# A change to a kernel

A Trainium2 kernel in raw Bass. Each change is traced through the code before it is run; then its result is given, and at the end why.

## The inputs

From the reference program:

~~~python
kernel_name = 'mk_decoder_preln_d1_seqx_r4_5e4649'
~~~

The reference program's inputs, by name, type and shape:

~~~text
x: float32 [4, 512, 512]
itok_BxS_13_99985: int32 [4, 512]
ctx_2048: float32 [4, 512, 512]
L0_attn_g_norm: float32 [512]
L0_attn_Wq: float32 [512, 2048]
L0_attn_Wkv: float32 [512, 256]
L0_attn_Wout: float32 [2048, 512]
L0_attn_g_out: float32 [512]
L0_ffn_w1: float32 [2048, 512]
L0_ffn_w2: float32 [512, 2048]
~~~

## The kernel

This version passes the check below. Parts that the changes do not touch are left out, as marked.

~~~python
import math
from contextlib import ExitStack
import numpy as np
import concourse.bass as bass
from concourse import mybir
F32 = mybir.dt.float32
F16 = mybir.dt.float16
BF16 = mybir.dt.bfloat16
I32 = mybir.dt.int32
U32 = mybir.dt.uint32
ALU = mybir.AluOpType
ACT = mybir.ActivationFunctionType
AX = mybir.AxisListType
P = 128
B, N, D = 4, 512, 512
HEADS, DH = 16, 128
DC = D // P
NT = N // P
TILES = B * NT
# ... lines 20 to 25 left out
ROW = D + 2
EPS = 1e-5
WS = 64.0
# ... lines 29 to 32 left out
def decoder_layer(nc, x, ids, ctx_w, g_norm, Wq, Wkv, Wout, g_out, w1, w2, out):
# ... lines 34 to 38 left out
    with stack:
# ... lines 40 to 46 left out
        OTA = sb("OTA", [P, TILES * ROW], F32)
# ... lines 48 to 57 left out
        V = sb("V", [P, 2, NT, 260], F16)
# ... lines 59 to 62 left out
        GO = sb("GO", [P, D], F32)
# ... lines 64 to 68 left out
        gws = sb("gws", [P, DC], F32)
# ... lines 70 to 72 left out
        mv = sb("mv", [P, NT, 2], F32)
        rs = sb("rs", [P, NT], F32)
        rst = sb("rst", [P, NT], F32)
# ... lines 76 to 81 left out
        rd = sb("rd", [P, 2, NT], F32)
# ... lines 83 to 98 left out
        OT = OTA[:, 0:8192].bitcast(F16)
# ... lines 100 to 105 left out
        X = OTA[:, :].rearrange("p (t n) -> p t n", n=ROW)
# ... lines 107 to 132 left out
        wq_in = sems("wq_in0", "wq_in1", "wq_in2", "wq_in3")
# ... lines 134 to 139 left out
        (kt, g_in, go_in, ids_in, wkv_in, ctx_in, ctx_out, h_out) = sems(
            "kt", "g_in", "go_in", "ids_in", "wkv_in", "ctx_in", "ctx_out", "h_out")
        (consts, pool_seq, dve_seq, setup, small_ps, pos_ready) = sems(
            "consts", "pool_seq", "dve_seq", "setup", "small_ps", "pos_ready")
        (wkv_hi, wkv_lo, wq_hi, wq_lo, wo_lo) = sems("wkv_hi", "wkv_lo", "wq_hi", "wq_lo", "wo_lo")
# ... lines 145 to 176 left out
        def xs(k):
            return P32[:, k * D:(k + 1) * D] if k < NT else XSR[:, k % 2, :]
        def xhl(k):
            return P16[:, 4096 + k * 1024:4096 + (k + 1) * 1024] if k < NT else XHLR[:, k % 2, :]
# ... lines 181 to 197 left out
        def wq_w(s, c, q):
            a = (s * DC + c) * HEADS * DH + q * 512
            return WQA[:, a:a + 512]
        def ot_block(b, h, s, t):
            r = s * NT + t
# ... lines 203 to 225 left out
        def prep_at(g, lag):
            b, r = divmod(g - lag, HEADS)
            return (b + 1) * NT + r // 2 if r % 2 == 0 and r < 8 and 0 <= b < B - 1 else None
# ... lines 229 to 257 left out
        def _(sp):
            def load_x(k):
                if k >= NT:
                    if k % 4 < 2:
                        sp.wait_ge(k_lo, 2 * (k // NT))
                        sp.wait_ge(v_lo, 2 * (k // NT))
                    else:
                        sp.wait_ge(x_lo, k - 1)
                sp.dma_start(xs(k), x_p[k]).then_inc(x_in[k % 4], 16)
            def turn_x(k):
                b, t = divmod(k, NT)
# ... lines 269 to 275 left out
            def turn_k(b):
                sp.wait_ge(k_lo, 2 * b + 2)
                if b >= 2:
                    sp.wait_ge(s_ps, 2 * HEADS * (b - 1))
                sp.dma_start_transpose(KT[:, b % 2, :].rearrange("p (a n) -> p a n", n=P), KTOK[:, :]
                                       ).then_inc(kt, 16)
            def turn_q(u):
                grp, t = divmod(u, NT)
# ... lines 284 to 318 left out
                a = 1024 + (p % 2) * 512
                sp.dma_start(SIDE[:, a:a + 512], lanes[p // HEADS][p % HEADS]).then_inc(sum_in[p % 2], 16)
            def load_ctx(p):
                if p == 0:
                    sp.wait_ge(wo_lo, HEADS - 1)
                else:
                    sp.wait_ge(ctx_lo, p)
                sp.dma_start(SIDE[:, 0:512], ctx_p[p]).then_inc(ctx_in, 16)
            def store_ctx(p):
                sp.wait_ge(ctx_lo, p + 1)
                sp.dma_start(ctx_split[p * P:(p + 1) * P, :], CO).then_inc(ctx_out, 16)
            def load_tern(p):
                if p >= 3:
                    sp.wait_ge(tern_b, p - 2)
                elif p == 1:
                    sp.wait_ge(ctx_out, HEADS * 16)
                elif p == 0:
                    sp.wait_ge(ctx_lo, HEADS)
                elif p == 2:
                    sp.wait_ge(w_abs, 2 * HEADS)
                sp.dma_start(SIDE[:, (p % 3) * 512:(p % 3) * 512 + 512], lanes[p // HEADS][p % HEADS]
                             ).then_inc(tern_in[p % 3], 16)
            def store_tern(p):
                sp.wait_ge(tern_b, p + 1)
                dst = (w1_tern, w2t_p)[p // HEADS]
                h = p % HEADS
                sp.dma_start(dst[h * P:(h + 1) * P, :], TO[:, p % 2, :]).then_inc(tern_out[p % 2], 16)
            def load_row(k):
                if k >= 2:
# ... lines 348 to 369 stand in the diff
            turn_q(4)
            for g in range(STEPS):
                b, h = divmod(g, HEADS)
                if h == 14 and b + 1 < B:
                    turn_k(b + 1)
                if HEADS <= g - 1 < 2 * HEADS:
                    store_ctx(g - 1 - HEADS)
                if b == 1:
                    load_ctx(h)
                if prep_at(g, 4) is not None:
                    turn_x(prep_at(g, 4))
                if prep_at(g, 0) is not None:
                    load_x(prep_at(g, 0))
                if out_at(g, -1) is not None:
                    load_row(out_at(g, -1))
                if 0 <= g - 4 - 2 * HEADS:
                    store_tern(g - 4 - 2 * HEADS)
                if b == 0 and 1 <= h < HEADS - 1:
                    load_wout(h + 1)
                for p in piece_at(g + 1):
                    load_sum(p)
                if g == 8:
                    sp.dma_start(idi[:, :], ids.rearrange("b (t p) -> p (b t)", p=P),
                                 allow_slow_non_contiguous=True).then_inc(ids_in, 16)
                if g + 5 < STEPS:
                    turn_q(g + 5)
                if g >= 1:
                    turn_o(g - 1)
                if g >= 2 * HEADS:
# ... lines 399 to 432 left out
            def turn_rows(t):
# ... lines 434 to 436 left out
                elif t == 3:
# ... lines 438 to 481 left out
                if 6 <= j < 10:
                    a = (j - 6) * 128
                    sp.dma_start_transpose(w2t[:, :, a:a + 128], w2_tern[a:a + 128, :]).then_inc(w2t_in, 16)
        @block.tensor
        def _(pe):
            def keys_values(n):
                b, j = divmod(n, 2)
                bank = kvbank(n)
                for i in range(2):
                    t = 2 * j + i
                    pe.wait_ge(xt[t], 16 * (b + 1))
                    if n >= 2 and i == 0:
                        pe.wait_ge(p_exp, 2 * (HEADS * (b - 1) + 11 + j) + 1)
                    for c in range(DC):
                        lh = [XT[b % 2][:, (s * DC + c) * N + t * P:(s * DC + c) * N + (t + 1) * P]
                              for s in range(2)]
                        rh = [WKV[:, (s * DC + c) * 256:(s * DC + c + 1) * 256] for s in range(2)]
                        if n == 0 and i == 0:
                            pe.wait_ge(wkv_lo, c + 1)
                        last = split_products(bank[:, i * 256:(i + 1) * 256], lh[0], lh[1], rh[0], rh[1],
                                              c == 0, c == DC - 1)
                last.then_inc(kv_ps, 1)
            def queries(u):
                grp, t = divmod(u, NT)
                b, q = divmod(grp, 4)
                if u < 4:
                    p, i = divmod(u, 2)
                    for tt in range(2):
                        a = (2 * i + tt) * P
# ... lines 511 to 526 stand in the diff
                elif 6 <= u < 20:
                    pe.wait_ge(q_lo, u - 3 if u < 8 else u - 1)
                elif u >= 20:
                    pe.wait_ge(q_lo, u if u > 20 else 19)
# ... lines 531 to 536 stand in the diff
            def scores(g):
                b, h = divmod(g, HEADS)
                grp, hh = divmod(g, 4)
                if h == 0:
                    pe.wait_ge(kt, 16 * (b + 1))
                if grp == 0 and hh % 2 == 0:
                    pe.wait_ge(qt[hh], 16)
                    pe.wait_ge(qt[hh + 1], 16)
                elif hh == 0:
                    for t in range(NT):
                        pe.wait_ge(qt[t], 16 * (grp + 1))
                for half in range(2):
                    if g >= 1:
                        pe.wait_ge(p_exp, 2 * (g - 1) + half + 1)
                    if half == 0 and kv_at(g - 1) is not None:
                        pe.wait_ge(kv_f, kv_at(g - 1) - 1)
                    if grp == 0:
                        qr = [QT0[:, hh // 2, :, s, :, hh % 2, :] for s in range(2)]
                    else:
                        qr = [QT[grp % 2][:, (4 * s + hh) * N:(4 * s + hh + 1) * N] for s in range(2)]
                    for j in (2 * half, 2 * half + 1):
                        last = split_products(
                            S[:, j * 512:(j + 1) * 512], KT[:, b % 2, j * P:(j + 1) * P],
                            KT[:, b % 2, N + j * P:N + (j + 1) * P], qr[0], qr[1], True, True)
                    last.then_inc(s_ps, 1)
            def values(g):
                b = g // HEADS
                pe.wait_ge(p_lo, 2 * g + 2)
                if g % HEADS == 0:
                    pe.wait_ge(v_lo, 2 * b + 2)
                for t in range(NT):
                    if t % 2 == 0 and g >= 1:
                        pe.wait_ge(o_lo, 2 * (g - 1) + t // 2 + 1)
                    elif t % 2 == 0:
                        pe.wait_ge(q_lo, 5 + t // 2)
                    o = o_half(t // 2)[:, t % 2, :]
                    for j in range(NT):
# ... lines 574 to 578 left out
                        last = nc.tensor.matmul(o, pl(g)[:, a:a + P], V[:, b % 2, j, 0:129], start=False,
                                                stop=j == NT - 1)
                    if t % 2:
                        last.then_inc(o_ps, 1)
            def outputs(n):
                b, s = divmod(n, HEADS)
                t, q = divmod(s, 4)
                k = b * NT + t
# ... lines 587 to 590 left out
                if q == 0:
# ... lines 592 to 595 left out
                    elif k == 12:
                        pe.wait_ge(q_lo, STEPS)
                    elif k > 12:
# ... lines 599 to 672 left out
            def down(j):
# ... lines 674 to 677 left out
                elif j >= 2:
# ... lines 679 to 708 left out
            def output(t):
# ... lines 710 to 716 left out
                elif t >= 1:
# ... lines 718 to 743 left out
            for part in range(2):
                nc.tensor.matmul((QB, OUTB)[part][:, :], same[:, :], HT[:, 2048 + part * 512:2560 + part * 512],
                                 start=True, stop=False)
            busy_wide(4)
            for part in range(2):
                pe.wait_ge((h_hi, h_lo)[part], TILES)
                for c in range(DC):
                    last = nc.tensor.matmul(placed(part, c), HR[:, (part * DC + c) * P:(part * DC + c + 1) * P],
                                            OH[:, 0:2 * P], start=False, stop=c % 2 == 1)
                last.then_inc(s_ps, 1)
                for c in range(DC):
                    last = nc.tensor.matmul((QB, OUTB)[part][:, c * P:(c + 1) * P],
                                            HR[:, (part * DC + c) * P:(part * DC + c + 1) * P],
                                            OH[:, 2 * P:3 * P], start=False, stop=c == DC - 1)
                last.then_inc(s_ps, 1)
            for j in range(MIX):
                if j < TILES:
                    pe.wait_ge(ht_in[j % 4], (j // 4 + 1) * 16)
                if j < PAIRS:
                    up(j)
                if 3 <= j < PAIRS:
                    down(j - 3)
                if j == PAIRS:
                    for i in range(PAIRS - 3, PAIRS):
                        down(i)
                if tile_at(j, 9) is not None:
                    hidden(j - 9)
                if tile_at(j, 11) is not None:
                    output(j - 11)
# ... lines 773 to 783 stand in the diff
                    act.wait_ge(xt[(k - 2) % 4], 16 * ((k - 2) // 4 + 1))
                nc.scalar.activation(xhl(k)[:, 0:D], xs(k), ACT.Copy).then_inc(x_hi, 1)
            def kv_copy(n):
                act.wait_ge(kv_ps, n + 1)
                act.wait_ge(x_lo, NT * (n // 2 + 1))
                nc.scalar.activation(kvf(n), kvbank(n), ACT.Copy).then_inc(kv_f, 1)
            def key_squares(n):
                if n < 2:
                    act.wait_ge(kv_ps, n + 1)
                else:
                    act.wait_ge(kv_f, n - 1)
                if n >= 1:
                    act.wait_ge(k_sq, n)
                if n >= 2:
                    act.wait_ge(k_rn, n - 1)
                for i in range(2):
                    last = nc.scalar.activation(junk[:, D + i * P:D + (i + 1) * P], kvf(n)[:, i * 256:i * 256 + P],
                                                ACT.Square, scale=1.0 / WS, accum_out=ks[:, n % 2, i:i + 1])
                last.then_inc(k_sq, 1)
            def value_high(n):
                b, j = divmod(n, 2)
                if b >= 2:
                    act.wait_ge(o_ps, 2 * HEADS * (b - 1))
                nc.scalar.activation(V[:, b % 2, 2 * j:2 * j + 2, 0:128],
                                     kvf(n).rearrange("p (a n) -> p a n", n=256)[:, :, 128:256], ACT.Copy
                                     ).then_inc(v_hi, 1)
            def key_high(n):
                b, j = divmod(n, 2)
                act.wait_ge(k_rn, n + 1)
                if b >= 1 and j == 0:
                    act.wait_ge(kt, 16 * b)
                for i in range(2):
                    t = 2 * j + i
                    last = nc.scalar.activation(KTOK[:, t * P:(t + 1) * P], kvf(n)[:, i * 256:i * 256 + P],
                                                ACT.Copy, scale=rk[:, n % 2, i:i + 1])
                last.then_inc(k_hi, 1)
            def query_squares(u):
# ... lines 821 to 825 left out
                for i in range(4):
                    last = nc.scalar.activation(junk[:, i * P:(i + 1) * P], qbank(u)[:, i * P:(i + 1) * P],
                                                ACT.Square, scale=16.0 / WS, accum_out=qs[:, u % 2, i:i + 1])
                last.then_inc(q_sq, 1)
            def query_high(u):
# ... lines 831 to 833 left out
                for i in range(4):
                    last = nc.scalar.activation(qtok(u)[:, i * P:(i + 1) * P], qbank(u)[:, i * P:(i + 1) * P],
                                                ACT.Copy, scale=rn[:, u % 2, i:i + 1])
# ... lines 837 to 843 left out
            def head_high(g):
# ... lines 845 to 848 left out
                for t in range(NT):
                    if t % 2 == 0:
                        act.wait_ge(o_rd, 2 * g + t // 2 + 1)
                    last = nc.scalar.activation(OTOK[:, g % 2, t * P:(t + 1) * P], o_tile(t), ACT.Copy,
                                                scale=rd[:, g % 2, t:t + 1])
                    if t % 2:
                        last.then_inc(o_hi, 1)
            def out_copy(k):
# ... lines 857 to 860 left out
                    act.wait_ge(h_lo, k - 1)
                nc.scalar.activation(OS[:, k % 2, :], outbank(k), ACT.Copy).then_inc(out_cp, 1)
            def h_high(k):
                act.wait_ge(h_f, k + 1)
                act.wait_ge(h_out, 16 * (k + 1))
                nc.scalar.activation(HR[:, 0:D], OS[:, k % 2, :], ACT.Copy).then_inc(h_hi, 1)
            def weight_sum(p):
                act.wait_ge(sum_in[p % 2], (p // 2 + 1) * 16)
                a = 1024 + (p % 2) * 512
                nc.scalar.activation(SIDE[:, a:a + 512], SIDE[:, a:a + 512], ACT.Abs,
                                     accum_out=wsum[:, p:p + 1]).then_inc(w_abs, 1)
            def ctx_high(p):
                act.wait_ge(ctx_in, (p + 1) * 16)
                if p == 0:
                    act.wait_ge(wo_lo, HEADS)
                else:
                    act.wait_ge(ctx_out, p * 16)
                nc.scalar.activation(CO[:, 0:D], SIDE[:, 0:512], ACT.Copy, scale=WS).then_inc(ctx_hi, 1)
            def tern_scale(p):
                act.wait_ge(tern_in[p % 3], (p // 3 + 1) * 16)
                if p == 0:
                    act.wait_ge(w_set, 1)
                a = (p % 3) * 512
                w = 4 + p // HEADS
                nc.scalar.activation(SIDE[:, a:a + 512], SIDE[:, a:a + 512], ACT.Identity, bias=magic,
                                     scale=wsc[:, w:w + 1]).then_inc(tern_a, 1)
            def tern_low(p):
                act.wait_ge(tern_c, p + 1)
                if p >= 2:
# ... lines 890 to 899 stand in the diff
                                     scale=gws[:, c:c + 1]).then_inc(wkv_hi, 1)
            nc.scalar.preload_act_table_set("natural_log_exp_and_others")
            act.wait_ge(consts, 1)
            for k in range(3):
                input_high(k)
            act.wait_ge(wkv_in, 16)
            act.wait_ge(setup, 1)
# ... lines 907 to 920 stand in the diff
            query_squares(1)
            query_high(0)
            query_high(1)
            query_squares(2)
            query_squares(3)
            query_high(2)
            query_high(3)
            query_squares(4)
            for g in range(STEPS):
                b, h = divmod(g, HEADS)
                if out_at(g, 0) is not None:
                    out_copy(out_at(g, 0))
                if g >= 1 and g + 5 < STEPS:
                    query_squares(g + 5)
                for half in range(2):
                    exponentials(g, half)
                if g == 0:
                    query_high(4)
                    query_squares(5)
                if g + 5 < STEPS:
                    query_high(g + 5)
                if prep_at(g, 3) is not None:
                    input_high(prep_at(g, 3))
                if out_at(g, 3) is not None:
                    h_high(out_at(g, 3))
                if g >= 1:
                    head_high(g - 1)
                if kv_at(g) is not None:
# ... lines 949 to 954 left out
                if 1 <= g < 1 + DC:
                    query_weight(3, g - 1)
# ... lines 957 to 972 left out
            def input_norm(t):
# ... lines 974 to 976 left out
                nc.scalar.activation(XSR[:, t % 2, :], X[:, t, 0:D], ACT.Identity, bias=fst[:, t % 2:t % 2 + 1],
                                     scale=fst[:, 2 + t % 2:3 + t % 2]).then_inc(fx, 1)
            def input_round(t):
                act.wait_ge(f127, t + 1)
                nc.scalar.activation(XSR[:, t % 2, :], XSR[:, t % 2, :], ACT.Identity, bias=magic,
                                     scale=fst[:, 6 + t % 2:7 + t % 2]).then_inc(fround, 1)
# ... lines 983 to 985 left out
                nc.scalar.activation(XQ[:, t % 2, :], XSR[:, t % 2, :], ACT.Copy, bias=-MAGIC).then_inc(xq, 1)
            def placed_high(t):
                act.wait_ge(s_ps, 2 * STEPS + 1 + t // 2)
                nc.scalar.activation(ht_part(0, t), placed_tile(0, t), ACT.Copy).then_inc(h_hi, 1)
            def gated_silu(j):
# ... lines 991 to 993 left out
                nc.scalar.activation(SIL[j % 2], O[:, (j % 2) * 512:(j % 2 + 1) * 512], ACT.Silu,
                                     scale=1.0 / WS).then_inc(silu, 1)
            def gated_high(j):
# ... lines 997 to 999 left out
                nc.scalar.activation(GHL[j % 2][:, 0:F].bitcast(BF16), GU[j % 2], ACT.Copy
                                     ).then_inc(gu_hi, 1)
            def hidden_gelu(t, half):
# ... lines 1003 to 1006 left out
                for i, cols in enumerate(gelu_parts(t, half)):
                    act.wait_ge(hid_ps[half], t + 1 + i)
                    nc.scalar.activation(H32[t % 2][:, cols], S[:, cols], ACT.Gelu, scale=fs1[:, t:t + 1]
                                         ).then_inc(gelu[half], 1)
            def hidden_whole(t):
                if t >= 2:
                    act.wait_ge(hqt[t % 2], (t // 2) * 16)
                for i, cols in enumerate(hid_parts(t)):
                    act.wait_ge(hid_round, t + 1 + i)
                    nc.scalar.activation(HIDQ[t % 2][:, cols], H32[t % 2][:, cols], ACT.Copy, bias=-MAGIC
# ... lines 1017 to 1044 left out
            nc.scalar.activation(HQT[1][:, 1024:2048], S[:, 1024:2048], ACT.Copy).then_inc(hqt_l, 1)
        @block.vector
        def _(dve):
            seq = [0]
            def link(ins):
                seq[0] += 1
                ins.then_inc(dve_seq, 1)
                dve.wait_ge(dve_seq, seq[0])
# ... lines 1053 to 1065 left out
            def routing_places():
                tmp = sc[:, 32:48]
                dve.wait_ge(small_ps, 2)
                rank, tot = sc[:, 64:128], sc[:, 128:192]
                link(nc.vector.tensor_copy(tot, OUTB[:, 64:128]))
                link(nc.vector.tensor_tensor_scan(sc[:, 192:256], sc[:, 256:320], tot, 0.0, ALU.mult,
                                                  ALU.add))
                first = sc[:, 192:256]
                link(nc.vector.tensor_tensor(first, first, tot, ALU.subtract))
                link(nc.vector.tensor_tensor(rank, OUTB[:, 0:64], first, ALU.add))
                link(nc.vector.tensor_tensor(rank, rank, scm[:, :], ALU.mult))
                link(nc.vector.tensor_reduce(tmp, rank.rearrange("p (e t) -> p t e", e=E), axis=AX.X,
                                             op=ALU.add))
                link(nc.vector.tensor_scalar(OH[:, :], sc[:, 512:512 + 3 * P], tmp[:, TILES - 1:TILES], None,
                                             ALU.is_equal))
                nc.vector.tensor_copy(posu[:, :], tmp).then_inc(pos_ready, 1)
            def routing_pairs():
                ek = sc[:, 400:400 + PAIRS]
                link(nc.vector.memset(ek, 0.0))
                for e in range(1, E):
                    link(nc.vector.tensor_scalar(sc[:, 340:355], sc[:, 320:335],
                                                 sc[:, 192 + e * TILES:193 + e * TILES], None, ALU.is_le))
                    link(nc.vector.tensor_reduce(sc[:, 360:361], sc[:, 340:355], axis=AX.X, op=ALU.add))
                    link(nc.vector.tensor_scalar(sc[:, 361:362], sc[:, 360:361], float(e), None, ALU.add))
                    link(nc.vector.tensor_scalar(sc[:, 440:440 + PAIRS], sc[:, 370:370 + PAIRS],
                                                 sc[:, 361:362], None, ALU.is_ge))
                    link(nc.vector.tensor_tensor(ek, ek, sc[:, 440:440 + PAIRS], ALU.add))
                link(nc.vector.tensor_copy(pair_e[:, :], ek))
                link(nc.vector.tensor_copy(table[:, 0:PAIRS], ek))
                link(nc.vector.tensor_tensor(sc[:, 440:440 + PAIRS], sc[:, 370:370 + PAIRS], ek,
                                             ALU.subtract))
# ... lines 1097 to 1111 stand in the diff
                    dve.wait_ge(x_mv, k)
                link(nc.vector.bn_stats(st6[:, 0, :], xs(k)))
                nc.vector.bn_aggr(mv[:, k % 4, :], st6[:, 0, :]).then_inc(x_mv, 1)
            def input_norm(k):
                dve.wait_ge(x_rs, k + 1)
                nc.vector.tensor_scalar(xs(k), xs(k), mv[:, k % 4, 0:1], rs[:, k % 4:k % 4 + 1], ALU.subtract,
                                        ALU.mult).then_inc(x_n, 1)
            def input_low(k):
                dve.wait_ge(x_hi, k + 1)
                nc.vector.tensor_tensor(xhl(k)[:, D:2 * D], xs(k), xhl(k)[:, 0:D], ALU.subtract
                                        ).then_inc(x_lo, 1)
            def value_low(n):
                b, j = divmod(n, 2)
                dve.wait_ge(v_hi, n + 1)
                nc.vector.tensor_tensor(V[:, b % 2, 2 * j:2 * j + 2, 130:258],
                                        kvf(n).rearrange("p (a n) -> p a n", n=256)[:, :, 128:256],
                                        V[:, b % 2, 2 * j:2 * j + 2, 0:128], ALU.subtract).then_inc(v_lo, 1)
            def key_low(n):
                b, j = divmod(n, 2)
                dve.wait_ge(k_hi, n + 1)
                if n < 2:
                    dve.wait_ge(v_hi, n + 1)
                for i in range(2):
                    t = 2 * j + i
                    last = nc.vector.scalar_tensor_tensor(
                        KTOK[:, N + t * P:N + (t + 1) * P], kvf(n)[:, i * 256:i * 256 + P],
                        rk[:, n % 2, i:i + 1], KTOK[:, t * P:(t + 1) * P], ALU.mult, ALU.subtract)
                last.then_inc(k_lo, 1)
            def query_low(u):
                dve.wait_ge(q_hi, u + 1)
                for i in range(4):
                    last = nc.vector.scalar_tensor_tensor(
                        qtok(u)[:, 512 + i * P:512 + (i + 1) * P], qbank(u)[:, i * P:(i + 1) * P],
                        rn[:, u % 2, i:i + 1], qtok(u)[:, i * P:(i + 1) * P], ALU.mult, ALU.subtract)
                last.then_inc(q_lo, 1)
            def probabilities(g, half):
# ... lines 1148 to 1150 left out
                elif g == 1:
# ... lines 1152 to 1162 left out
            def head_low(g, bank):
                dve.wait_ge(o_hi, 2 * g + bank + 1)
                for t in (2 * bank, 2 * bank + 1):
                    last = nc.vector.scalar_tensor_tensor(
                        OTOK[:, g % 2, 512 + t * P:512 + (t + 1) * P], o_tile(t), rd[:, g % 2, t:t + 1],
                        OTOK[:, g % 2, t * P:(t + 1) * P], ALU.mult, ALU.subtract)
# ... lines 1169 to 1178 left out
            def out_rows(k):
                src, row = OS[:, k % 2, :], ROWB[:, k % 2, 0:D]
                if k == 0:
                    dve.wait_ge(go_in, 16)
# ... lines 1183 to 1186 left out
                nc.vector.scalar_tensor_tensor(src, src if k < 12 else outbank(k), mvo[:, k % 2, 0:1], GO[:, :],
                                               ALU.subtract, ALU.mult).then_inc(o_n, 1)
                dve.wait_ge(o_rs, k + 1)
                dve.wait_ge(o_n, k + 1)
                nc.vector.scalar_tensor_tensor(row, src, rso[:, k % 2, 0:1], row, ALU.mult, ALU.add
# ... lines 1192 to 1197 left out
            def h_norm(k):
                dve.wait_ge(h_rs, k + 1)
                nc.vector.tensor_scalar(OS[:, k % 2, :], ROWB[:, k % 2, 0:D], mvo[:, k % 2, 2:3],
                                        rso[:, k % 2, 1:2], ALU.subtract, ALU.mult).then_inc(h_f, 1)
# ... lines 1202 to 1209 left out
            def ctx_low(p):
                dve.wait_ge(ctx_hi, p + 1)
                nc.vector.scalar_tensor_tensor(CO[:, D:2 * D], SIDE[:, 0:512], WS, CO[:, 0:D], ALU.mult,
# ... lines 1213 to 1218 left out
            def weight_scales():
                dve.wait_ge(w_abs, 2 * HEADS)
                nc.vector.tensor_reduce(wsc[:, 0:2], wsum[:, :].rearrange("p (w h) -> p w h", w=2), axis=AX.X,
                                        op=ALU.add).then_inc(w_scale, 1)
            def weight_scales_set():
                dve.wait_ge(small_ps, 3)
                link(nc.vector.tensor_scalar(wsc[:, 2:4], OUTB[:, 0:2], 1.0 / (HID * D), EPS, ALU.mult,
                                             ALU.max))
                link(nc.vector.tensor_scalar(wsc[:, 6:8], wsc[:, 2:4], 1.0 / 127.0, None, ALU.mult))
                nc.vector.reciprocal(wsc[:, 4:6], wsc[:, 2:4]).then_inc(w_set, 1)
            input_stats(0)
            input_stats(1)
            input_norm(0)
            input_stats(2)
            input_norm(1)
            dve.wait_ge(small_ps, 1)
            nc.vector.tensor_scalar(gws[:, :], QB[:, 0:DC], WS, None, ALU.mult).then_inc(setup, 1)
            input_low(0)
            input_stats(3)
            input_norm(2)
            input_low(1)
            input_low(2)
            input_norm(3)
            dve.wait_ge(setup, 1)
            for c in range(DC):
                dve.wait_ge(wkv_hi, c + 1)
                weight_low(WKV[:, (DC + c) * 256:(DC + c + 1) * 256],
                           P16[:, 0:2048].bitcast(F32)[:, c * 256:(c + 1) * 256],
                           WKV[:, c * 256:(c + 1) * 256], c).then_inc(wkv_lo, 1)
# ... lines 1248 to 1271 stand in the diff
                if HEADS <= g - 1 < 2 * HEADS:
                    ctx_low(g - 1 - HEADS)
                if g == HEADS:
                    routing_places()
                if kv_at(g - 2) is not None:
                    key_low(kv_at(g - 2))
                probabilities(g, 0)
                if g == 2 * HEADS:
# ... lines 1280 to 1285 stand in the diff
                    head_sums(g - 1, 1)
# ... lines 1287 to 1292 stand in the diff
                    head_low(g - 1, 1)
                if kv_at(g - 1) is not None:
                    value_low(kv_at(g - 1))
                if prep_at(g, 3) is not None:
                    input_low(prep_at(g, 3))
                if prep_at(g, 2) is not None:
                    input_norm(prep_at(g, 2))
                if prep_at(g, 1) is not None:
                    input_stats(prep_at(g, 1))
                if out_at(g, 3) is not None:
                    h_low(out_at(g, 3))
                if out_at(g, 2) is not None:
                    h_norm(out_at(g, 2))
                if out_at(g, 1) is not None:
# ... lines 1307 to 1315 stand in the diff
                    routing_counts()
                if g == HEADS + 1:
                    routing_pairs()
                if g == 2 * HEADS - 1:
                    weight_scales()
                if g >= 2 * HEADS + 2:
                    tern_clip(g - 2 * HEADS - 2)
            head_sums(STEPS - 1, 0)
            head_sums(STEPS - 1, 1)
            out_stats(11)
            head_low(STEPS - 1, 0)
            head_low(STEPS - 1, 1)
            tern_clip(2 * HEADS - 2)
            out_rows(11)
            tern_clip(2 * HEADS - 1)
            h_norm(11)
            h_low(11)
            for k in range(12, TILES):
                out_stats(k)
                out_rows(k)
                h_norm(k)
                last_high(k)
                h_low(k)
            def placed_low(t):
                dve.wait_ge(s_ps, 2 * STEPS + 3 + t // 2)
                nc.vector.tensor_copy(ht_part(1, t), placed_tile(1, t)).then_inc(h_lo, 1)
            def gated(j):
                dve.wait_ge(silu, j + 1)
                if j >= 2:
                    dve.wait_ge(gu_lo, j - 1)
                nc.vector.scalar_tensor_tensor(GU[j % 2], O[:, (j % 2) * 512:(j % 2 + 1) * 512], GS / WS,
                                               SIL[j % 2], ALU.mult, ALU.mult).then_inc(gu, 1)
# ... lines 1348 to 1351 left out
            def expert_sum(j):
# ... lines 1353 to 1357 left out
                nc.vector.tensor_scalar(
                    fst[:, 8:9], X[:, bass.ds(tile, 1), D:D + 1].rearrange("p a d -> p (a d)"),
                    pair_e[:, j:j + 1], 1.0 / (GS * WS), ALU.is_equal, ALU.mult).then_inc(mask, 1)
# ... lines 1361 to 1363 left out
                nc.vector.scalar_tensor_tensor(row, ybank(j), fst[:, 8:9], row, ALU.mult, ALU.add
# ... lines 1365 to 1371 left out
            def tile_scale(t):
# ... lines 1373 to 1379 left out
                nc.vector.tensor_scalar(q, fst[:, 10:11], 127.0, None, ALU.mult).then_inc(f127, 1)
            def hidden_scale(t):
# ... lines 1382 to 1403 left out
                nc.vector.tensor_scalar(q, fst[:, 13:14], 127.0, None, ALU.mult).then_inc(hid_127, 1)
                dve.wait_ge(hid_127, t + 1)
                for cols in hid_parts(t):
                    nc.vector.tensor_scalar(H32[t % 2][:, cols], H32[t % 2][:, cols], q, MAGIC, ALU.mult, ALU.add
# ... lines 1408 to 1413 left out
            def residual(t):
# ... lines 1415 to 1417 left out
                nc.vector.scalar_tensor_tensor(row, y2bank(t), fst[:, 20 + t % 4:21 + t % 4], row,
                                               ALU.mult, ALU.add).then_inc(x4, 1)
# ... lines 1420 to 1450 left out
        def _(pool):
            seq = [1]
            def link(ins):
                seq[0] += 1
                ins.then_inc(pool_seq, 1)
                pool.wait_ge(pool_seq, seq[0])
# ... lines 1457 to 1477 left out
            def input_rstd(k):
                i = k % 4
                pool.wait_ge(x_mv, k + 1)
                link(nc.gpsimd.tensor_scalar(rst[:, i:i + 1], mv[:, i, 1:2], 1.0 + EPS, EPS * EPS, ALU.mult,
# ... lines 1482 to 1484 left out
            def key_norm(n):
# ... lines 1486 to 1489 left out
                link(nc.gpsimd.tensor_scalar(kst[:, s, :], ks[:, s, :], 256.0, 256e-12, ALU.mult, ALU.add))
                nc.gpsimd.tensor_tensor(rk[:, s, :], kst[:, s, :], half4[:, 0:2], ALU.pow).then_inc(k_rn, 1)
            def query_norm(u):
# ... lines 1493 to 1496 left out
                link(nc.gpsimd.tensor_scalar(qst[:, s, :], qs[:, s, :], 1.0, 1e-12, ALU.mult, ALU.add))
                nc.gpsimd.tensor_tensor(rn[:, s, :], qst[:, s, :], half4[:, :], ALU.pow).then_inc(q_rn, 1)
            def wout_parts(h):
                pool.wait_ge(wo_in[h % 2], (h // 2 + 1) * 16)
                a, w = h * 2 * D, SIDE[:, (h % 2) * 512:(h % 2) * 512 + 512]
                link(nc.gpsimd.tensor_scalar(w, w, WS, None, ALU.mult))
                link(nc.gpsimd.tensor_copy(WOA[:, a:a + D], w))
                nc.gpsimd.tensor_tensor(WOA[:, a + D:a + 2 * D], w, WOA[:, a:a + D], ALU.subtract
                                        ).then_inc(wo_lo, 1)
            def out_rstd(k, col, ready, eps, done):
                s = k % 2
                pool.wait_ge(ready, k + 1)
                link(nc.gpsimd.tensor_scalar(rsot[:, s, col:col + 1], mvo[:, s, 2 * col + 1:2 * col + 2], 1.0,
                                             eps, ALU.mult, ALU.add))
                nc.gpsimd.tensor_tensor(rso[:, s, col:col + 1], rsot[:, s, col:col + 1], half4[:, 0:1],
                                        ALU.pow).then_inc(done, 1)
            def place(k):
                return bass.IndirectOffsetOnAxis(ap=posu[:, k:k + 1], axis=0)
            def scatter_row(k):
                if k == 0:
                    pool.wait_ge(pos_ready, 1)
                pool.wait_ge(x2, k + 1)
                pool.wait_ge(row_id, k + 1)
                nc.gpsimd.indirect_dma_start(sorted_rows, place(k), ROWB[:, k % 2, :], None
                                             ).then_inc(row_out[k % 2], 16)
            def scatter_zeros():
                link(nc.gpsimd.memset(HR[:, :], 0.0))
                pool.wait_ge(pos_ready, 1)
                nc.gpsimd.indirect_dma_start(sorted_h, place(TILES - 1), HR[:, :], None).then_inc(h_out, 16)
            def scatter_h(k):
                if k == TILES - 1:
                    for t in range(3):
                        pool.wait_ge(ht_in[t], 16)
                pool.wait_ge(h_lo, k + 1)
# ... lines 1531 to 1537 stand in the diff
                query_norm(u)
            wout_parts(0)
            for g in range(STEPS):
                if g + 5 < STEPS:
                    query_norm(g + 5)
                if kv_at(g - 1) is not None:
                    key_norm(kv_at(g - 1))
                if prep_at(g, 2) is not None:
# ... lines 1546 to 1551 stand in the diff
                    out_rstd(out_at(g, 2), 1, h_mv, EPS, h_rs)
                if out_at(g, 2) is not None:
                    scatter_row(out_at(g, 2))
                if out_at(g, 4) is not None:
                    scatter_h(out_at(g, 4))
                if g == HEADS + 2:
                    scatter_zeros()
            scatter_h(10)
            for k in range(11, TILES):
                out_rstd(k, 0, o_mv, OUT_EPS, o_rs)
                out_rstd(k, 1, h_mv, EPS, h_rs)
                if k < TILES - 1:
                    scatter_row(k)
                scatter_h(k)
            scatter_row(TILES - 1)
            def tile_rstd(t):
                m = t % 2
                pool.wait_ge(fmv, t + 1)
                if t >= 2:
                    pool.wait_ge(fx, t - 1)
                link(nc.gpsimd.tensor_scalar(rsot[:, m, 0:1], mvo[:, m, 1:2], 1.0, EPS, ALU.mult, ALU.add))
                nc.gpsimd.tensor_tensor(fst[:, 2 + m:3 + m], rsot[:, m, 0:1], half4[:, 0:1], ALU.pow
                                        ).then_inc(f_rs, 1)
                pool.wait_ge(f_rs, t + 1)
                nc.gpsimd.tensor_scalar(fst[:, m:m + 1], mvo[:, m, 0:1], fst[:, 2 + m:3 + m], -1.0, ALU.mult,
                                        ALU.mult).then_inc(f_nm, 1)
            def tile_step(t):
                pool.wait_ge(fclip, t + 1)
                nc.gpsimd.tensor_scalar(fs1[:, t:t + 1], fst[:, 4 + t % 2:5 + t % 2], wsc[:, 6:7], 0.0, ALU.mult,
                                        ALU.add).then_inc(f_s1, 1)
            def hidden_step(t):
# ... lines 1583 to 1585 left out
                nc.gpsimd.tensor_scalar(fst[:, 20 + t % 4:21 + t % 4], fst[:, 16 + t % 4:17 + t % 4], wsc[:, 7:8],
                                        0.0, ALU.mult, ALU.add).then_inc(hid_step, 1)
# ... lines 1588 to 1624 left out
~~~

## The check

Each version is built for the chip and then run in the instruction-level simulator with its race detector on. The run must end, and the outputs must be finite and agree with the reference within bounds. A version can fail by a data race, a semaphore race, a deadlock, NaN or inf, wrong values, a read of memory that it has not written, or a refusal by the build. The simulator fills memory that was never written with NaN and refuses most reads of bytes that still belong to an earlier tile. The race detector takes semaphore waits and drains, with what follows from them, as order. Queue order serves between TensorE's matmuls and transposes, except in the row-tile case below; on another engine it does not order a compute instruction's write after an earlier compute instruction's read, whatever the distance. It also counts as data races, when nothing orders them, two engines on one PSUM bank and 32-partition quadrant, reads included; two matmuls from different row tiles of one tiling mode into one bank and quadrant; and two Pool instructions in which different Q7 cores both read or both write the same 16 partitions, the cores being counted from each operand's start partition. A wait on an engine's compute instruction covers its earlier compute instructions. Most reads of SBUF or PSUM bytes last written under another tensor's name are refused, padding included.

## Change 1, to the kernel above

~~~diff
--- before.py
+++ after.py
@@ -348,22 +348,26 @@
                     sp.wait_ge(row_out[k % 2], (k // 2) * 16)
                     sp.wait_ge(h_f if k < 14 else h_lo, k - 1)
                 sp.dma_start(ROWB[:, k % 2, 0:D], x_p[k]).then_inc(row_in[k % 2], 16)
-            def load_wq(q):
-                sp.dma_start(OTA[:, q * 2048:(q + 1) * 2048].rearrange("p (c n) -> p c n", c=DC),
-                             Wq[:, q * 512:(q + 1) * 512].rearrange("(c p) n -> p c n", p=P)
-                             ).then_inc(wq_in[q], 16)
-            for k in range(NT):
+            def load_wq(q, a=0, e=512):
+                sp.dma_start(OTA[:, q * 2048:(q + 1) * 2048].rearrange("p (c n) -> p c n", c=DC)[:, :, a:e],
+                             Wq[:, q * 512 + a:q * 512 + e].rearrange("(c p) n -> p c n", p=P)
+                             ).then_inc(wq_in[q if a == 0 else 3], 16)
+            for k in range(2):
                 load_x(k)
             sp.dma_start(gn, g_norm.rearrange("(a n) -> a n", a=1)).then_inc(g_in, 16)
+            for k in range(2, NT):
+                load_x(k)
             sp.dma_start(P16[:, 0:2048].bitcast(F32).rearrange("p (c n) -> p c n", c=DC),
                          Wkv.rearrange("(c p) n -> p c n", p=P)).then_inc(wkv_in, 16)
-            load_wq(0)
+            load_wq(0, 0, 256)
             for k in range(NT):
                 turn_x(k)
+            load_wq(0, 256, 512)
+            load_wq(1)
+            turn_k(0)
             load_wq(2)
             for h in range(2):
                 load_wout(h)
-            turn_k(0)
             for u in range(NT):
                 turn_q(u)
             load_wq(3)
@@ -511,16 +515,14 @@
                         for c in range(DC):
                             lh = [XT[0][:, (s * DC + c) * N + a:(s * DC + c) * N + a + P] for s in range(2)]
                             rh = [wq_w(s, c, 0)[:, p * 256:(p + 1) * 256] for s in range(2)]
-                            if u == 0 and tt == 0:
-                                pe.wait_ge(wq_lo, c + 1)
+                            if i == 0 and tt == 0:
+                                pe.wait_ge(wq_lo, p * DC + c + 1)
                             last = split_products(qbank(u)[:, tt * 256:(tt + 1) * 256], lh[0], lh[1], rh[0], rh[1],
                                                   c == 0, c == DC - 1)
                     last.then_inc(q_ps, 1)
                     return
                 if u % HEADS < 4:
                     pe.wait_ge(xt[t], 16 * (b + 1))
-                if b == 0 and t == 0:
-                    pe.wait_ge(wq_lo, DC * (q + 1))
                 if u in (4, 5):
                     pe.wait_ge(k_lo, 2)
                     pe.wait_ge(v_lo, 2)
@@ -531,6 +533,8 @@
                 for c in range(DC):
                     lh = [XT[b % 2][:, (s * DC + c) * N + t * P:(s * DC + c) * N + (t + 1) * P]
                           for s in range(2)]
+                    if b == 0 and t == 0:
+                        pe.wait_ge(wq_lo, DC * (q + 1) + c + 1)
                     last = split_products(qbank(u), lh[0], lh[1], wq_w(0, c, q), wq_w(1, c, q),
                                           c == 0, c == DC - 1)
                 last.then_inc(q_ps, 1)
@@ -773,11 +777,11 @@
         @block.scalar
         def _(act):
             off_p, magic = cst[:, 0:1], cst[:, 1:2]
-            def query_weight(q, c):
-                act.wait_ge(wq_in[q], 16)
-                ins = nc.scalar.activation(wq_w(0, c, q), OTA[:, q * 2048 + c * 512:q * 2048 + (c + 1) * 512],
-                                           ACT.Copy, scale=gws[:, c:c + 1])
-                ins.then_inc(wq_hi, 1)
+            def query_weight(q, c, n=512):
+                act.wait_ge(wq_in[q], 32 if q == 3 else 16)
+                a = q * 2048 + c * 512
+                nc.scalar.activation(wq_w(0, c, q)[:, 0:n], OTA[:, a:a + n], ACT.Copy, scale=gws[:, c:c + 1]
+                                     ).then_inc(wq_hi, 1)
             def input_high(k):
                 act.wait_ge(x_n, k + 1)
                 if k >= NT + 2:
@@ -890,10 +894,6 @@
                     act.wait_ge(tern_out[p % 2], (p // 2) * 16)
                 nc.scalar.activation(TO[:, p % 2, :], SIDE[:, (p % 3) * 512:(p % 3) * 512 + 512], ACT.Copy,
                                      bias=-MAGIC).then_inc(tern_b, 1)
-            def load_wq(q):
-                act.dma_start(OTA[:, q * 2048:(q + 1) * 2048].rearrange("p (c n) -> p c n", c=DC),
-                              Wq[:, q * 512:(q + 1) * 512].rearrange("(c p) n -> p c n", p=P)
-                              ).then_inc(wq_in[q], 16)
             def key_value_weight(c):
                 nc.scalar.activation(WKV[:, c * 256:(c + 1) * 256],
                                      P16[:, 0:2048].bitcast(F32)[:, c * 256:(c + 1) * 256], ACT.Copy,
@@ -907,14 +907,12 @@
             for c in range(DC):
                 key_value_weight(c)
             input_high(3)
-            load_wq(1)
             for c in range(DC):
-                query_weight(0, c)
+                query_weight(0, c, 256)
             key_squares(0)
             key_high(0)
             value_high(0)
             key_squares(1)
-            query_weight(1, 0)
             value_high(1)
             key_high(1)
             query_squares(0)
@@ -1097,15 +1095,19 @@
                 nc.vector.tensor_copy(table[:, 32:32 + PAIRS], sc[:, 440:440 + PAIRS]).then_inc(pos_ready, 1)
             def weight_low(dst, src, hi, c):
                 return nc.vector.scalar_tensor_tensor(dst, src, gws[:, c:c + 1], hi, ALU.mult, ALU.subtract)
-            def query_weight_high(q, c):
-                dve.wait_ge(wq_in[q], 16)
-                link(nc.vector.tensor_scalar(wq_w(0, c, q), OTA[:, q * 2048 + c * 512:q * 2048 + (c + 1) * 512],
-                                             gws[:, c:c + 1], None, ALU.mult))
-            def query_weight(q, c):
-                if q in (0, 3) or (q == 1 and c == 0):
-                    dve.wait_ge(wq_hi, (0, DC, 0, DC + 1)[q] + c + 1)
-                weight_low(wq_w(1, c, q), OTA[:, q * 2048 + c * 512:q * 2048 + (c + 1) * 512],
-                           wq_w(0, c, q), c).then_inc(wq_lo, 1)
+            def query_weight_high(q, c, a=0, e=512):
+                dve.wait_ge(wq_in[q if a == 0 else 3], 16)
+                m = q * 2048 + c * 512
+                link(nc.vector.tensor_scalar(wq_w(0, c, q)[:, a:e], OTA[:, m + a:m + e], gws[:, c:c + 1], None,
+                                             ALU.mult))
+            def query_weight(q, c, a=0, e=512):
+                if q == 0 and a == 0:
+                    dve.wait_ge(wq_hi, c + 1)
+                elif q == 3:
+                    dve.wait_ge(wq_hi, DC + c + 1)
+                m = q * 2048 + c * 512
+                weight_low(wq_w(1, c, q)[:, a:e], OTA[:, m + a:m + e], wq_w(0, c, q)[:, a:e], c
+                           ).then_inc(wq_lo, 1)
             def input_stats(k):
                 dve.wait_ge(x_in[k % 4], 16 * (k // 4 + 1))
                 if k >= 1:
@@ -1248,24 +1250,24 @@
             input_low(3)
             dve.wait_ge(consts, 1)
             for c in range(DC):
-                query_weight(0, c)
+                query_weight(0, c, 0, 256)
             key_low(0)
             value_low(0)
-            query_weight_high(1, 1)
-            query_weight(1, 1)
-            query_weight(1, 0)
+            for c in range(DC):
+                query_weight_high(0, c, 256, 512)
+                query_weight(0, c, 256, 512)
             key_low(1)
             value_low(1)
-            for c in range(2, DC):
+            for c in range(3):
                 query_weight_high(1, c)
                 query_weight(1, c)
-            query_weight_high(2, 0)
-            query_weight(2, 0)
             query_low(0)
             query_low(1)
+            query_weight_high(1, 3)
+            query_weight(1, 3)
             for u in range(2, NT):
-                query_weight_high(2, u - 1)
-                query_weight(2, u - 1)
+                query_weight_high(2, u - 2)
+                query_weight(2, u - 2)
                 query_low(u)
             for g in range(STEPS):
                 b, h = divmod(g, HEADS)
@@ -1280,6 +1282,9 @@
                     weight_scales_set()
                 if g >= 1:
                     head_sums(g - 1, 0)
+                if g == 1:
+                    query_weight_high(2, 3)
+                    query_weight(2, 3)
                 if g >= 1 and g + 5 < STEPS:
                     query_low(g + 5)
                 if g >= 1:
@@ -1287,6 +1292,8 @@
                 probabilities(g, 1)
                 if g == 0:
                     query_low(4)
+                    query_weight_high(2, 2)
+                    query_weight(2, 2)
                     query_low(5)
                 if g >= 1:
                     head_low(g - 1, 0)
@@ -1307,9 +1314,6 @@
                     out_rows(out_at(g, 1))
                 if out_at(g, 0) is not None:
                     out_stats(out_at(g, 0))
-                if g == 1:
-                    query_weight_high(2, 3)
-                    query_weight(2, 3)
                 if 2 <= g < 2 + DC:
                     query_weight(3, g - 2)
                 if g == HEADS - 5:
@@ -1531,7 +1535,6 @@
                 nc.gpsimd.indirect_dma_start(sorted_h, place(k), HR[:, :], None).then_inc(h_out, 16)
             for k in range(NT):
                 input_rstd(k)
-            nc.gpsimd.dma_start(GO[:, :], g_out.partition_broadcast(P)).then_inc(go_in, 16)
             for n in range(2):
                 key_norm(n)
             for u in range(5):
@@ -1546,6 +1549,8 @@
                     input_rstd(prep_at(g, 2))
                 if 1 <= g < HEADS:
                     wout_parts(g)
+                if g == HEADS - 2:
+                    nc.gpsimd.dma_start(GO[:, :], g_out.partition_broadcast(P)).then_inc(go_in, 16)
                 if out_at(g, 1) is not None:
                     out_rstd(out_at(g, 1), 0, o_mv, OUT_EPS, o_rs)
                 if out_at(g, 2) is not None:
~~~

### Trace

1. The hunks in order.
- SP prologue: `load_wq(q, a, e)` splits Wq quarter 0 into two halves. The second half increments `wq_in[3]`. `gn` moves behind the first two x loads, load 1 moves to SP, and `turn_k(0)` moves before load 2.
- PE `queries`: for u<4 the per-chunk `wq_lo` waits now come at u=2 as well as u=0, and for t==0 the wait becomes per chunk.
- ACT: `query_weight` takes a width and waits 32 for q==3. ACT's `load_wq` and its `query_weight(1, 0)` go.
- DVE: `query_weight_high`/`query_weight` take column ranges, and the prologue and steps g=0 and g=1 are reordered.
- Pool: the GO load moves to g == 14.

2. Shapes of the split load. `OTA[:, 0:2048]` viewed as [128, 4, 512] and cut `[:, :, 0:256]` is [128, 4, 256]. The source `Wq[:, 0:256]` rearranged is also [128, 4, 256]. The second call covers 256:512 on both sides. Loads 1, 2 and 3 keep a=0, e=512. Chunk c of quarter 0 is at OTA columns c*512, which matches `m = q * 2048 + c * 512` with `m + a:m + e`. The halves interleave without a shared byte, and the ranges agree.

3. Two DMAs now increment `wq_in[3]`. Can DVE's wait of 16 be met by the wrong one? DVE waits in `query_weight_high(0, c, 256, 512)`. SP issues `load_wq(3)` only after `turn_q(0..3)`, whose bodies are left out. Before them SP runs `turn_k(0)`, which prints `sp.wait_ge(k_lo, 2)`. The second `k_lo` comes from `key_low(1)`, and DVE runs that after all four `query_weight_high(0, c, 256, 512)`. So when load 3 is issued, DVE has already seen the full 16 of the first DMA. The Trainium skill warns that two DMAs in flight on one semaphore can fill each other's count. Here they are never in flight together. ACT's wait of 32 needs both. This closes on `turn_k(0)` alone.

4. `wq_in[0]` gets 16 from the first half only. ACT waits 16 and reads `OTA[:, a:a + n]` with n=256, which is that half. DVE's `query_weight(0, c, 0, 256)` has no DMA wait of its own, but its `wq_hi` wait of c+1 follows ACT's, so the load is ordered.

5. `wq_hi` counts. ACT makes 4 for quarter 0, then quarter 3 at g=1..4, making 5..8. DVE waits c+1 for the first half and `DC + c + 1` = 5..8 for q==3. Removing `query_weight(1, 0)` removes one increment, and the old base `DC + 1` falls to `DC` accordingly. The second half and quarters 1 and 2 have high parts written by DVE through `link`, which waits for completion before the low part reads them. No count is off.

6. `wq_lo` counts in DVE order: first half 1..4, second half 5..8, quarter 1 chunks 0..2 9..11, chunk 3 12, quarter 2 chunks 0 and 1 at u=2,3 13 and 14, chunk 2 at g=0 15, chunk 3 at g=1 16, quarter 3 17..20. On PE, u=0 (p=0, i=0) waits 1..4 and u=2 (p=1) waits 5..8. u=1 and u=3 follow on the same queue and use the same halves. Quarter q at t==0 waits `DC * (q + 1) + c + 1`: 9..12, 13..16, 17..20. Every wait matches the chunk it reads. PE's reads of ACT-written high parts are ordered through DVE's wait on `wq_hi`.

7. Does the prologue deadlock? SP's `turn_k(0)` needs `key_low(1)`, hence the second-half load, which SP issued before it. Load 1 is also before it. DVE then does quarter 1 chunks 0..2 and needs `q_hi` for u=0,1. PE's u=0 and u=1 need only `wq_lo` 4. Load 2 is issued after `turn_k(0)` and before any `turn_q`, and DVE first needs it at `query_weight_high(2, 0)`, past `key_low(1)`. u=2 needs 8, already reached before `key_low(1)`. PE's prologue order is left out; key products of block 0 standing before queries(2) is all that is required. Nothing printed puts a query first.

8. Steady loop. Could PE stop at queries(8) waiting for 16, given at g=1 after `head_sums(0, 0)`? For u=8 PE also waits `q_lo` 7, made by `query_low(6)`, which stands after the moved `query_weight(2, 3)` at g=1. The older wait already implies 16. At g=0, chunk 2 stands between `query_low(4)` and `query_low(5)` and waits only for load 2, long issued. Queries 4 and 5 need 12, reached in the prologue. Quarter 3 ends at 20 at g=5 as before, and its per-chunk waits end at that last increment, as the old bound 16 of 16 did.

9. OTA reuse. `OT` views the same columns, and `turn_o(0)` comes at g=1. Its waits and `ot_block` are left out. The quarter 2 chunk 3 read moves earlier on DVE, ahead of `head_low(0, ...)`, so the change only tightens that order. Quarter 3 reads at g=2..5 are not moved.

10. ACT and PSUM. Removing a SBUF-only activation between `key_squares(1)` and `value_high(1)` drops a wait on `wq_in[1]`, which DVE now takes itself. `key_low` still waits `k_hi` and, for n<2, `v_hi`, so the two engines stay apart on the kv banks. For n<2 `value_low(n)` follows those on DVE.

11. GO. Pool issues it once at g=14, and `out_rows(0)` waits `go_in` 16. The output of block 0 needs heads 0..15, so that row comes after g=15. Pool's queue at g=14 depends only on work of steps up to g=14 and cannot wait on that row. `gn` after x loads 0 and 1: `load_x(k)` for k<4 has no wait, so SP reaches it.

12. Weighing. The riskiest new access is the shared `wq_in[3]`, closed by `sp.wait_ge(k_lo, 2)` in `turn_k(0)` before load 3. Semaphore totals agree everywhere printed. The residue is PE's hidden prologue order and the hidden `turn_q` and `turn_o` lines. A pass is the forecast.

Verdict before the run: it passes the check (chance of passing: 86 in 100).

### Result

The version passed the check. It also gave the right result on a Trainium2 chip.

## Why change 1 passed

A near version failed with a semaphore race:

~~~text
SemaphoreRace: SP (I-67) increments semaphore 120:wq_in0 from 16 to 32 and is not ordered after Activation (I-11869)'s wait for it >= 16, which can be met by SP (I-58) (incremented it to 16) and also by this update: on hardware the wait may pass after either.
~~~

From that version to this one:

~~~diff
--- before.py
+++ after.py
@@ -352,5 +352,5 @@
                 sp.dma_start(OTA[:, q * 2048:(q + 1) * 2048].rearrange("p (c n) -> p c n", c=DC)[:, :, a:e],
                              Wq[:, q * 512 + a:q * 512 + e].rearrange("(c p) n -> p c n", p=P)
-                             ).then_inc(wq_in[q], 16)
+                             ).then_inc(wq_in[q if a == 0 else 3], 16)
             for k in range(2):
                 load_x(k)
@@ -779,5 +779,5 @@
             off_p, magic = cst[:, 0:1], cst[:, 1:2]
             def query_weight(q, c, n=512):
-                act.wait_ge(wq_in[q], 16)
+                act.wait_ge(wq_in[q], 32 if q == 3 else 16)
                 a = q * 2048 + c * 512
                 nc.scalar.activation(wq_w(0, c, q)[:, 0:n], OTA[:, a:a + n], ACT.Copy, scale=gws[:, c:c + 1]
@@ -1097,5 +1097,5 @@
                 return nc.vector.scalar_tensor_tensor(dst, src, gws[:, c:c + 1], hi, ALU.mult, ALU.subtract)
             def query_weight_high(q, c, a=0, e=512):
-                dve.wait_ge(wq_in[q], 16 if a == 0 else 32)
+                dve.wait_ge(wq_in[q if a == 0 else 3], 16)
                 m = q * 2048 + c * 512
                 link(nc.vector.tensor_scalar(wq_w(0, c, q)[:, a:e], OTA[:, m + a:m + e], gws[:, c:c + 1], None,
~~~

The riskiest point is that quarter 0 of Wq now arrives by two DMAs that have different readers. ACT's `query_weight(0, c, 256)` needs only the first half, and DVE's `query_weight_high(0, c, 256, 512)` only the second.

In the near version both DMAs incremented `wq_in[0]`, and ACT waited for 16. SP could raise `wq_in0` from 16 to 32 with nothing ordering that after ACT's wait or after the first DMA's increment, so the wait could be met by either update. The message names exactly this: "increments semaphore 120:wq_in0 from 16 to 32 and is not ordered after Activation (I-11869)'s wait".

Here `.then_inc(wq_in[q if a == 0 else 3], 16)` leaves `wq_in[0]` one increment, and moves the second half to `wq_in[3]`. That semaphore has two increments as well, but the second, from `load_wq(3)`, is issued after `turn_k(0)`, which does `sp.wait_ge(k_lo, 2)`. `key_low(1)` makes that count, and DVE reaches it only after its wait for 16 on `wq_in[3]`. ACT's wait there is 32, which needs both.

The rule behind the message: an increment that an earlier wait does not count but could also be met by must be ordered after that wait, or after the increments that the wait counts. The DMA page of the Trainium skill supports it: increments of two DMAs in flight on one semaphore mix.

The trace in hindsight. Step 3 decided it: it chained `load_wq(3)` through `sp.wait_ge(k_lo, 2)` to DVE's wait for 16. Step 4 gives the `wq_in[0]` half.

In step 8, "as before" holds for g=5 and not for the count: the old total was 16, and the removed wait `DC * (q + 1)` asked for 16 of it at q = 3, as the step says. Quarter 3 now ends at 20, and the per-chunk waits end at 20 of 20.

The counts in steps 5 and 6 recount correctly: `wq_hi` 8, `wq_lo` 20. Step 7 rested on PE's left-out prologue order, and step 9 on left-out lines of `turn_o` and `ot_block`. The pass settles both for the simulator; the chip run gave the right result.

To carry over. When one load is split into two DMAs with different readers, check for each semaphore they use that a later increment is ordered after every earlier wait it could also satisfy, or after the increments that such a wait counts, following the chain across engines.
